# A change to a kernel

A Trainium2 kernel in raw Bass. Each change is traced through the code before it is run; then its result is given, and at the end why.

## The inputs

From the reference program:

~~~python
kernel_name = 'mk_conv_preact_d4_conv_nchw256_r4_baff97'
~~~

The reference program's inputs, by name, type and shape:

~~~text
x: float32 [32, 64, 28, 28]
L0_conv_fc1_w: float32 [16, 64]
L0_conv_fc2_w: float32 [256, 16]
L0_conv_fc2_b: float32 [256]
L0_conv_weight: float32 [4, 64, 64, 3, 3]
L1_conv_weight: float32 [64, 64, 3, 3]
L1_conv_w_scale: float32 [4]
L1_conv_ps_scale_p: float32 [4]
L1_conv_ps_scale_n: float32 [4]
L3_conv_w_proj: float32 [192, 64]
L3_conv_b_proj: float32 [192]
L3_conv_gn_w: float32 [64]
L3_conv_gn_b: float32 [64]
L3_conv_w_out: float32 [64, 64]
L3_conv_b_out: float32 [64]
~~~

## The kernel

This version passes the check below. Parts that the changes do not touch are left out, as marked.

~~~python
from contextlib import ExitStack
import numpy as np
import concourse.bass as bass
from concourse import mybir
B, C, H, W = 32, 64, 28, 28
T = H * W
NP = B // 2
HC = H // 2
CH = HC * W
BANK = 512
HID, KEXP = 16, 4
NG, GC = 4, 16
HP, WP = H + 2, W + 2
FLAT = HP * WP - 2
NH, DK = 4, 16
TT = 4 * W
NT = T // TT
NU = NT * NH
NW = NU // 2
DEN_ROWS = 28
EPS = 1e-5
MAGIC = 1.5 * 2.0**23
QN, QP, QW = -128.0, 127.0, 3.0
F32, BF16, F16 = mybir.dt.float32, mybir.dt.bfloat16, mybir.dt.float16
ALU = mybir.AluOpType
ACT = mybir.ActivationFunctionType
AX = mybir.AxisListType
FIELDS = [
# ... lines 29 to 34 left out
AT = {}
# ... lines 36 to 39 left out
PARAMS = _at
W0_COLS = KEXP * C * 9
W1_ROWS = GC * 3 * 2
W1_COLS = NG * 3 * 128
ROWS_HM, ROWS_L, ROWS_ALL = DK * 6, DK * 7, DK * 7 + 2
def build(nc, x_in, params, w0_in, w1_in, out):
    ctx = ExitStack()
    with ctx:
        def sb(name, shape, dt=F32):
            return ctx.enter_context(nc.sbuf_tensor(name, shape, dt))
        def sem(name):
            return ctx.enter_context(nc.semaphore(name))
        x = sb("x", [128, NP, T])
        par = sb("par", [128, PARAMS])
        def P(name, rows=128):
            return par[0:rows, AT[name][0]:AT[name][1]]
        bn = sb("bn", [128, 2, 6])
# ... lines 57 to 59 left out
        gmean = sb("gmean", [128, NP])
        grstd = sb("grstd", [128, NP])
# ... lines 62 to 70 left out
        ARENA = 134 * 1024 // 4
        arena = sb("arena", [128, ARENA])
        cut = [0]
        def part(shape, dt=F32):
            n = int(np.prod(shape[1:])) * mybir.dt.size(dt) // 4
            a = arena[0:shape[0], cut[0]:cut[0] + n]
            cut[0] += n
            assert cut[0] <= ARENA, cut[0]
            if dt is not F32:
                a = a.bitcast(dt)
            names = " ".join("abcde"[:len(shape) - 1])
            if len(shape) > 2:
                a = a.rearrange(f"p ({names}) -> p {names}", **dict(zip("abcde", shape[1:])))
            return a
        w0 = part([128, KEXP, C * 9])
        agg = part([128, C * 9])
        aggd = part([128, 9, 2, C])
        convw = [part([128, 9, 128]) for _ in range(2)]
        pad0 = [part([128, HP, WP]) for _ in range(2)]
        pooled = part([128, NP])
        hid = part([2 * HID, NP])
        logit = part([128, NP, KEXP])
        lmax = part([128, NP])
        prob = part([128, NP, KEXP])
        w1_raw = part([W1_ROWS, NG, 3, 128])
        split1 = [part([128, 2, HP * WP], F16) for _ in range(2)]
        shifted = [part([W1_ROWS, NG, HP * WP], F16) for _ in range(2)]
        xn1 = part([128, T])
# ... lines 99 to 137 left out
        ps = ctx.enter_context(nc.psum_tensor("ps", [128, 8, BANK], F32))
        def two(bank, cols=CH, rows=slice(0, 128)):
            return ps[rows, bank:bank + 2, 0:cols]
        def halves(a):
            return a.rearrange("p (c n) -> p c n", c=2)
        def xp(p):
            return x[:, bass.ds(p, 1), :].rearrange("p a t -> p (a t)")
        def col(a, p):
            return a[:, bass.ds(p, 1)]
        def lin(f, s0, i, per):
            return f(s0) if i is None else i * (f(s0 + per) - f(s0)) + f(s0)
# ... lines 149 to 156 left out
        s_var = sem("s_var")
        s_root = sem("s_root")
        s_l0v = sem("s_l0v")
        s_l0t = sem("s_l0t")
        s_l0s = sem("s_l0s")
        s_agg = sem("s_agg")
        s_aggt = sem("s_aggt")
        s_convw = sem("s_convw")
        s_pad = sem("s_pad")
        s_conv = sem("s_conv")
        s_added = sem("s_added")
        s_scales = sem("s_scales")
        s_prep = sem("s_prep")
        s_w1q = sem("s_w1q")
        s_xn1 = sem("s_xn1")
        s_hi = sem("s_hi")
        s_split = sem("s_split")
        s_shift = [sem(f"s_shift{n}") for n in range(2)]
        s_psum1 = sem("s_psum1")
# ... lines 176 to 203 left out
        s_passed = {e: sem(f"s_passed_{e}".replace(".", "_"))
                    for e in (nc.sync.engine, nc.gpsimd.engine, nc.vector.engine)}
        s_init = sem("s_init")
        block = ctx.enter_context(nc.Block())
        AHEAD = 8
        def has_qk(s):
            return s % 2 == 1 and (s + 3) // 2 < NP
        def has_v(s):
            return s % 2 == 0 and (s + 2) // 2 < NP
        def has_out(s):
            return s % 2 == 0 and s >= 2
        def has_max(s, v):
            return s + 1 + (v + AHEAD) // NU < B
        U_Q, U_K, U_V, U_OUT = 2, 5, 5, 18
        U_RECIP = 8, 16
        U_LAST = NU - AHEAD - 1
        U_MT = U_LAST + 1
        U_NEGM = U_MT + 2
# ... lines 222 to 234 left out
        FIRST = ["q", "k", "v", "mt", "q", "k"]
        def at_ring(s, what):
            return len(FIRST) + sum(len(list(ring(t))) for t in range(s)) + list(ring(s)).index(what)
        BANK_ACC, BANK_MAX, MAX_BANKS = 4, 5, 3
        def weighed(u):
            return (u - 3) // 2 if u % 2 else None
        U_ACC0 = 2 * (NT - 1) + 3
        def max_units(s, u=0):
            return NU + AHEAD + NU * s + u
        def n_qk(s):
            return 2 + sum(has_qk(t) for t in range(s))
        def n_v(s):
            return 1 + sum(has_v(t) for t in range(s))
        def n_out(s):
            return sum(has_out(t) for t in range(s))
        STACK_DMAS = 6 * NH
        def n_pool(s):
            return 9 * n_qk(s) + 2 * n_out(s)
        STEP_LOOP = 4, B // 4 - 2, 4
        PAIR_LOOP = 4, NP // 2 - 3, 2
        def l3_steps(step, eng):
            for s in range(4):
                step(s, None)
            with eng.Fori(0, STEP_LOOP[1]) as i:
                for j in range(4):
                    step(4 + j, i)
            for s in range(B - 4, B):
                step(s, None)
        def pair_steps(step, eng):
            for p in range(4):
                step(p, None)
            with eng.Fori(0, PAIR_LOOP[1]) as i:
                for j in range(2):
                    step(4 + j, i)
            for p in (NP - 2, NP - 1):
                step(p, None)
        def at_pair(p, i):
            return p if i is None else 2 * i + p
        def wait_apart(eng, semaphore, value):
            eng.wait_ge(semaphore, value)
            if not isinstance(value, int):
                eng.sem_inc(s_passed[eng.engine], 1)
        @block.sync
        def _(sp):
            sp.dma_start(par[:, :], params).then_inc(s_par, 16)
            x_dram = x_in.rearrange("(n i) c h w -> (i c) n (h w)", i=2)
            out_dram = out.rearrange("(n i) c h w -> (i c) n (h w)", i=2)
            for q in range(4):
                for i2 in range(2):
                    sp.dma_start(x[i2 * C:(i2 + 1) * C, 4 * q:4 * q + 4, :],
                                 x_in.rearrange("(n i) c h w -> i c n (h w)", i=2)[i2, :, 4 * q:4 * q + 4, :]
                                 ).then_inc(s_x[q], 16)
                if q == 0:
                    sp.dma_start(w0[:, :, :].rearrange("p k n -> p (k n)"), w0_in).then_inc(s_par, 16)
            sp.dma_start(w1_raw.rearrange("p g y n -> p (g y n)"), w1_in).then_inc(s_w1, 16)
            def shift_step(p, i):
                wait_apart(sp, s_split, lin(lambda q: q + 1, p, i, 2))
                for im in range(2):
                    if p >= 1:
                        wait_apart(sp, s_psum1, lin(lambda q: 8 * (q - 1) + 4 * im + 4, p, i, 2))
                    for g in range(NG):
                        for k in range(2):
                            src = split1[p % 2][im * C + g * GC:im * C + (g + 1) * GC, k, :]
                            over = bass.AP(src.tensor, src.offset, [list(src.ap)[0], [1, 3], [1, FLAT]])
                            sp.dma_start(shifted[im][k * 3 * GC:(k + 1) * 3 * GC, g, 0:FLAT],
                                         over).then_inc(s_shift[im], 16)
            pair_steps(shift_step, sp)
            def stack(im, s, i):
                to = (s + 3) % 4
                for h in range(NH):
                    r = im * C + h * DK
                    qp, kp = q_parts[r:r + DK, :, :], k_parts[r:r + DK, :, :]
                    for part in range(2):
                        rows = slice(part * 3 * DK, (part + 1) * 3 * DK)
                        sp.dma_start(qs[to][rows, h, :],
                                     qp[:, part:part + 1, :].to_broadcast([DK, 3, T])).then_inc(s_stack[im], 16)
                        sp.dma_start(ks[to][rows, h, :], kp[:, :, :]).then_inc(s_stack[im], 16)
                    sp.dma_start(qs[to][ROWS_HM:ROWS_L, h, :], qp[:, 2, :]).then_inc(s_stack[im], 16)
                    sp.dma_start(ks[to][ROWS_HM:ROWS_L, h, :], kp[:, 0, :]).then_inc(s_stack[im], 16)
            def minus_max(n, s, i):
                wait_apart(sp, s_negm, 1 if s < 0 else lin(lambda t: t + 2, s, i, 4))
                for k in range(2):
                    sp.dma_start(qs[n % 4][ROWS_L + k:ROWS_L + k + 1, :, :].rearrange("p h t -> p (h t)"),
                                 negm[:, k, :]).then_inc(s_mrow, 16)
            sp.wait_ge(s_ones, 1)
            sp.wait_ge(s_pool, 9)
            stack(0, -3, None)
            stack(1, -2, None)
            minus_max(0, -1, None)
            sp.wait_ge(s_pool, 18)
            stack(0, -1, None)
            def l3_dma(s, i):
                if s + 1 < B:
                    minus_max((s + 1) % 4, s, i)
                if has_qk(s):
                    wait_apart(sp, s_pool, lin(lambda t: n_pool(t) + 9, s, i, 4))
                    if s >= 1:
                        wait_apart(sp, s_s, lin(lambda t: NU * t, s, i, 4))
                    stack(0, s, i)
                if has_v(s):
                    if s >= 1:
                        wait_apart(sp, s_s, lin(lambda t: NU * t, s, i, 4))
                    stack(1, s, i)
                if s % 2 == 1 and s >= 3:
# ... lines 339 to 348 left out
        def _(pool):
            chain = [0]
            def link(ins):
                chain[0] += 1
                ins.then_inc(s_prep, 1)
                pool.wait_ge(s_prep, chain[0])
# ... lines 355 to 368 left out
            def low(p, i):
                pool.wait_ge(s_hi, lin(lambda q: q + 1, p, i, 2))
                nc.gpsimd.tensor_tensor(
                    split1[p % 2][:, 1, :].rearrange("p (y x) -> p y x", y=HP)[:, 1:1 + H, 1:1 + W],
                    xn1[:, :].rearrange("p (y x) -> p y x", y=H),
                    split1[p % 2][:, 0, :].rearrange("p (y x) -> p y x", y=HP)[:, 1:1 + H, 1:1 + W],
                    ALU.subtract).then_inc(s_split, 1)
# ... lines 376 to 400 left out
            def add_xs(p):
                nc.gpsimd.tensor_tensor(xp(p), xp(p), xs[:, :], ALU.add).then_inc(s_pool, 1)
# ... lines 403 to 408 left out
            def spread(img, n):
                wait_apart(pool, s_acc, n)
                pool.dma_start(den_packed[:, :], heads[img % 4][DK:128:2 * DK, :]).then_inc(s_packed, 16)
            def gather(n):
                wait_apart(pool, s_recip, n)
                pool.dma_start(den_row[:, :], den_packed[:, :]).then_inc(s_row, 16)
            def fan_out(n16, before):
                wait_apart(pool, s_row, n16)
                if not isinstance(before, int) or before > 0:
                    wait_apart(pool, s_head, before)
                src = den_row[:, :]
                (row, _), (step, cols) = list(src.ap)
                pool.dma_start(den[:, :], bass.AP(src.tensor, src.offset, [[row, NH], [0, 2 * DK], [step, cols]])
                               ).then_inc(s_den, 16)
            def divide(img, n16):
                a = heads[img % 4][:, :]
                pool.wait_ge(s_den, n16)
                nc.gpsimd.tensor_tensor(a, a, den[:, :], ALU.mult).then_inc(s_head, 1)
            def l3_pool(s, i):
                num = lin(lambda t: t, s, i, 4)
# ... lines 429 to 449 left out
            def out_step(n, k, p):
                wait_apart(pool, s_gate, k)
                nc.gpsimd.tensor_tensor(xp(p), xp(p), proj[:, :], ALU.add).then_inc(s_pool, 1)
                nc.gpsimd.tensor_tensor(gate[:, :], proj[:, :], gate[:, :], ALU.mult).then_inc(s_pool, 1)
                wait_apart(pool, s_pool, n(2))
                nc.gpsimd.tensor_tensor(xp(p), xp(p), gate[:, :], ALU.add).then_inc(s_done, 1)
            l3_steps(l3_pool, pool)
            spread(B - 1, 2 * B)
# ... lines 458 to 462 left out
        def _(act):
            def roots(layer):
                act.wait_ge(s_var, layer + 1)
                nc.scalar.activation(root[:, :], tot[:, :], ACT.Sqrt).then_inc(s_root, 1)
            roots(0)
            act.wait_ge(s_l0v, 3)
            nc.scalar.activation(prob[:, :, :], logit[:, :, :], ACT.Exp).then_inc(s_l0s, 1)
            def l0(p, i):
                act.wait_ge(s_aggt, lin(lambda q: q + 1, p, i, 2))
                if p >= 2:
                    act.wait_ge(s_conv, lin(lambda q: 2 * (q - 1), p, i, 2))
                nc.scalar.activation(convw[p % 2][:, :, :].rearrange("p (b t) n -> p b (t n)", b=3),
                                     ps[:, 0:3, 0:3 * 128], ACT.Copy).then_inc(s_convw, 1)
            pair_steps(l0, act)
            roots(1)
            def l1(p, i):
                act.wait_ge(s_xn1, lin(lambda q: q + 1, p, i, 2))
                if p >= 2:
                    for n in range(2):
                        act.wait_ge(s_shift[n], lin(lambda q: 32 * NG * (q - 1), p, i, 2))
                nc.scalar.activation(
                    split1[p % 2][:, 0, :].rearrange("p (y x) -> p y x", y=HP)[:, 1:1 + H, 1:1 + W],
                    xn1[:, :].rearrange("p (y x) -> p y x", y=H), ACT.Copy).then_inc(s_hi, 1)
                if p >= 1:
                    quantise(p - 1, i)
            def quantise(p, i):
                for u in range(2 * NG):
                    act.wait_ge(s_psum1, lin(lambda q: 8 * q + u + 1, p, i, 2))
                    if 8 * p + u >= 4:
                        act.wait_ge(s_quant, lin(lambda q: 8 * q + u - 3, p, i, 2))
                    nc.scalar.activation(halves(rounded[u % 4]), two(2 * (u % 2)), ACT.Identity,
                                         bias=magic[:, 0:1], scale=ratio[:, u % NG:u % NG + 1]
                                         ).then_inc(s_round, 1)
# ... lines 496 to 499 left out
            def copy2(k, to, q, p, i):
                act.wait_ge(s_t2[k], lin(lambda r: r + q - p + 1, p, i, 2))
                for b, (t0, t1) in enumerate(((0, 4), (4, NT))):
                    nc.scalar.activation(
                        to[q % 2][:, t0:t1, :].rearrange("p t n -> p (t n)"),
                        ps[0:TT, 2 * k + b, 0:(t1 - t0) * 128], ACT.Copy).then_inc(s_e2[k], 1)
            def l2(p, i):
                copy2(0, x_t, p, p, i)
                if p >= 1:
                    copy2(2, row_t, p - 1, p, i)
# ... lines 510 to 513 left out
            def take_q(n, place):
                act.wait_ge(s_s, n + 1)
                nc.scalar.activation(halves(q32), two(2 * place), ACT.Identity, bias=q_bias[:, 0:1],
                                     scale=DK**0.5).then_inc(s_taken, 1)
            def take_k(n, place):
                act.wait_ge(s_s, n + 1)
                nc.scalar.activation(halves(k32), two(2 * place), ACT.Identity, bias=P("bk"),
                                     scale=1.0).then_inc(s_taken, 1)
            def take_v(n, place, a, b):
                act.wait_ge(s_s, n + 1)
                for k, (t0, t1) in enumerate(((0, 4), (4, NT))):
                    src = ps[0:TT, 2 * place + k, 0:(t1 - t0) * 128].rearrange(
                        "p (t i h d) -> p i t h d", i=2, h=NH, d=DK)
                    for im, to in enumerate((a, b)):
                        last = nc.scalar.activation(to[:, t0:t1, :, 0:DK], src[:, im], ACT.Copy)
                last.then_inc(s_taken, 1)
            def take_mt(n, place, img):
                act.wait_ge(s_s, n + 1)
                if not isinstance(img, int) or img > 0:
                    act.wait_ge(s_negm, img)
                nc.scalar.activation(neg32[:, :], ps[0:NU, 2 * place, 0:TT], ACT.Copy,
                                     scale=-1.0).then_inc(s_taken, 1)
            def take_out(n, place):
                act.wait_ge(s_s, n + 1)
                nc.scalar.activation(halves(proj), two(2 * place), ACT.Identity, bias=half_b_out[:, 0:1],
                                     scale=0.5).then_inc(s_taken, 1)
                act.wait_ge(s_taken, n + 1)
                nc.scalar.activation(gate[:, :], proj[:, :], ACT.Tanh).then_inc(s_gate, 1)
            def take_heads(img, c, pv):
                act.wait_ge(s_pv, pv)
                nc.scalar.activation(heads[img % 4][:, c * CH:(c + 1) * CH], ps[:, BANK_ACC, 0:CH],
                                     ACT.Copy).then_inc(s_acc, 1)
            act.wait_ge(s_ones, 1)
            act.wait_ge(s_init, 3)
            take_q(0, 0)
            take_k(1, 1)
            take_v(2, 0, vs[0], vs[1])
            take_mt(3, 1, 0)
            act.wait_ge(s_pool, 9)
            take_q(4, 0)
            take_k(5, 1)
            def l3(s, i):
                for what in ring(s):
# ... lines 557 to 571 left out
                    else:
# ... lines 573 to 576 left out
                        nc.scalar.activation(probs[w % 2][:, 2 * pair:2 * pair + 2, :],
                                             two(2 * place, rows=slice(0, TT)), ACT.Exp).then_inc(s_taken, 1)
                        if what == 1 and s >= 1:
                            take_heads(s - 1, 1, lin(lambda t: NW * t, s, i, 4))
# ... lines 581 to 588 left out
        def _(pe):
            def group_stats(layer, bank=7):
                pe.wait_ge(s_stat, 2 * layer + 1)
                nc.tensor.matmul(ps[:, bank, 0:NP], P("pair_mean"), chan[:, :],
                                 start=True, stop=True).then_inc(s_gmean, 1)
                pe.wait_ge(s_stat, 2 * layer + 2)
                nc.tensor.matmul(ps[:, bank, NP:2 * NP], P("pair_mean"), tot[:, :],
                                 start=True, stop=True).then_inc(s_gmean, 1)
            pe.wait_ge(s_par, 32)
            group_stats(0)
            pe.wait_ge(s_l0v, 1)
            nc.tensor.matmul(ps[0:2 * HID, 6, 0:NP], P("fc1"), pooled[:, :], start=True, stop=True).then_inc(s_l0t, 1)
            pe.wait_ge(s_l0v, 2)
            for k in range(KEXP):
                last = nc.tensor.matmul(ps[:, 5, k * NP:(k + 1) * NP],
                                        P("fc2", 2 * HID)[:, k * 128:(k + 1) * 128],
                                        hid[:, :], start=True, stop=True)
            last.then_inc(s_l0t, 1)
            def l0_transpose(p, i):
                pe.wait_ge(s_agg, lin(lambda q: q + 1, p, i, 2))
                if p >= 1:
                    pe.wait_ge(s_convw, lin(lambda q: q, p, i, 2))
                for t in range(9):
                    last = nc.tensor.transpose(ps[:, t // 3, (t % 3) * 128:(t % 3 + 1) * 128],
                                               aggd[:, t, :, :].rearrange("p a b -> p (a b)"), P("ident"))
                last.then_inc(s_aggt, 1)
            def l0(p, i):
                if p == 0:
                    l0_transpose(0, None)
                pe.wait_ge(s_convw, lin(lambda q: q + 1, p, i, 2))
                pe.wait_ge(s_pad, lin(lambda q: q + 1, p, i, 2))
                for c in range(2):
                    bank = 3 + 2 * (p % 2) + c
                    if p >= 2:
                        pe.wait_ge(s_added, lin(lambda q: 2 * (q - 2) + c + 1, p, i, 2))
                    for t in range(9):
                        y, z = t // 3 + c * HC, t % 3
                        last = nc.tensor.matmul(ps[:, bank, 0:CH], convw[p % 2][:, t, :],
                                                pad0[p % 2][:, y:y + HC, z:z + W],
                                                start=(t == 0), stop=(t == 8))
                    last.then_inc(s_conv, 1)
                    if c == 0 and p + 1 < NP:
                        l0_transpose(p + 1, i)
            pair_steps(l0, pe)
            group_stats(1)
            pe.wait_ge(s_w1q, 1)
            def l1_conv(p, i):
                for im in range(2):
                    pe.wait_ge(s_shift[im], lin(lambda q: 32 * NG * (q + 1), p, i, 2))
                    for g in range(NG):
                        u = NG * im + g
# ... lines 640 to 663 left out
            def l1(p, i):
                l1_conv(p, i)
                if p >= 1:
                    l1_sum(p - 1, i)
# ... lines 668 to 670 left out
            def step2(k, q, p, i):
                def at(n, m=1):
                    return lin(lambda r: m * (r + q - p) + n, p, i, 2)
                b = q % 2
                if k == 0:
                    pe.wait_ge(s_xn2, at(1))
                    if q >= 1:
                        pe.wait_ge(s_e2[0], at(0, 2))
# ... lines 679 to 694 left out
                        last = nc.tensor.transpose(ps[0:TT, bank, n * 128:(n + 1) * 128], src, P("ident"))
# ... lines 696 to 700 left out
            def l2(p, i):
                step2(0, p, p, i)
                if p >= 1:
                    step2(2, p - 1, p, i)
                step2(1, p, p, i)
                if p >= 1:
                    step2(3, p - 1, p, i)
# ... lines 708 to 729 left out
            def max_t(place):
                nc.tensor.transpose(ps[0:NU, 2 * place, 0:TT], mx_all[:, :],
                                    P("ident", TT)[:, 0:TT]).then_inc(s_s, 1)
            def qk_product(name, place):
                for c in range(2):
                    last = nc.tensor.matmul(ps[:, 2 * place + c, 0:CH], P(name), xs[:, c * CH:(c + 1) * CH],
                                            start=True, stop=True)
                last.then_inc(s_s, 1)
            def v_product(place):
                for t in range(NT):
                    last = nc.tensor.matmul(ps[0:TT, 2 * place + t // 4, (t % 4) * 128:(t % 4 + 1) * 128],
                                            xs[:, t * TT:(t + 1) * TT], P("wv"), start=True, stop=True)
                last.then_inc(s_s, 1)
            def out_product(place, img):
                for c in range(2):
                    for im in range(2):
                        last = nc.tensor.matmul(ps[im * C:(im + 1) * C, 2 * place + c, 0:CH], P("w_out"),
                                                heads[(img + im) % 4][:, c * CH:(c + 1) * CH], start=True, stop=True)
                last.then_inc(s_s, 1)
            def scores(s, u, place):
                w, pair = divmod(u, 2)
                c, jt = divmod(w, NT)
                for j in range(2):
                    h = 2 * pair + j
                    last = nc.tensor.matmul(
                        ps[0:TT, 2 * place + j, 0:CH], ks[s % 4][0:ROWS_ALL, h, jt * TT:(jt + 1) * TT],
                        qs[s % 4][0:ROWS_ALL, h, c * CH:(c + 1) * CH], start=True, stop=True)
                last.then_inc(s_s, 1)
            def weigh(s, w):
                jt = w % NT
                for h in range(NH):
                    last = nc.tensor.matmul(ps[32 * h:32 * h + 32, BANK_ACC, 0:CH], vs[s % 4][:, jt, h, :],
                                            probs[w % 2][:, h, :], start=(jt == 0), stop=(jt == NT - 1),
                                            tile_position=(0, 32 * h))
                last.then_inc(s_pv, 1)
            def free_place(n):
                pe.wait_ge(s_taken, n - 1)
# ... lines 767 to 785 left out
                def weigh_now(u):
                    w = weighed(u)
                    if w == -1 and s >= 1:
                        weigh(s - 1, NW - 1)
                    elif w is not None and w >= 0:
                        if w == 0 and s >= 1 or w == NT:
                            pe.wait_ge(s_acc, lin(lambda t: 2 * t + w // NT, s, i, 4))
                        weigh(s, w)
# ... lines 794 to 829 left out
        def _(dve):
            v = nc.vector
            chain = [0, 0, None]
            def link(ins, apart=False):
                chain[0] += 1
                ins.then_inc(s_dve, 1)
                n = chain[0]
                n = n if chain[2] is None else chain[2] * chain[1] + n
                if apart:
                    wait_apart(dve, s_dve, n)
                else:
                    dve.wait_ge(s_dve, n)
            def stats(p):
                for c in range(2):
                    last = v.bn_stats(bn[:, c, :], halves(xp(p))[:, c, :])
                link(last, apart=True)
                link(v.bn_aggr(mv_pair[:, :], bn[:, :, :].rearrange("p a b -> p (a b)")))
                link(v.tensor_scalar(mv[:, bass.ds(p, 1), :].rearrange("p a b -> p (a b)"), mv_pair[:, :],
                                     1.0, None, ALU.mult))
            def group_stats(layer, mean, var, gm, gr, bank=7):
                v.tensor_copy(chan[:, :], mean).then_inc(s_stat, 1)
                dve.wait_ge(s_gmean, 2 * layer + 1)
                link(v.tensor_copy(gm[:, :], ps[:, bank, 0:NP]))
                link(v.tensor_tensor(dev[:, :], mean, gm[:, :], ALU.subtract))
                link(v.tensor_tensor(tot[:, :], dev[:, :], dev[:, :], ALU.mult))
                v.tensor_tensor(tot[:, :], tot[:, :], var, ALU.add).then_inc(s_stat, 1)
                dve.wait_ge(s_gmean, 2 * layer + 2)
                v.tensor_scalar(tot[:, :], ps[:, bank, NP:2 * NP], EPS, None, ALU.add).then_inc(s_var, 1)
                dve.wait_ge(s_root, layer + 1)
                link(v.reciprocal(tmp[:, :], root[:, :]))
# ... lines 860 to 862 left out
                link(v.reciprocal(gr[:, :], tmp[:, :]))
            def normalise(to, p, like=None):
                src = xp(p) if like is None else like(xp(p))
                return v.tensor_scalar(to, src, col(gmean, p), col(grstd, p), ALU.subtract, ALU.mult)
            def looped(step, eng_range, links):
                first, rounds, size = eng_range
                start, chain[1] = chain[0], links
                with dve.Fori(0, rounds) as i:
                    chain[2] = i
                    for j in range(size):
                        step(first + j, i)
                    assert chain[0] - start == links, chain[0] - start
                chain[0], chain[2] = start + links * rounds, None
            v.memset(aggd[:, :, :, :], 0.0).then_inc(s_init, 1)
            for b in pad0:
                last = v.memset(b[:, :, :], 0.0)
            last.then_inc(s_init, 1)
            dve.wait_ge(s_init, 2)
            for p in range(NP):
                if p % 4 == 0:
                    dve.wait_ge(s_x[p // 4], 32)
                stats(p)
            dve.wait_ge(s_par, 32)
            link(v.reciprocal(ratio[:, :], P("l1_sps")))
            v.reciprocal(inv_sw[:, :], P("l1_sw")).then_inc(s_scales, 1)
            link(v.tensor_tensor(ratio[:, :], ratio[:, :], P("l1_sw"), ALU.mult))
            link(v.tensor_scalar(sps[:, :], P("l1_sps"), P("l1_sign"), None, ALU.mult))
# ... lines 890 to 896 left out
            group_stats(0, mv[:, :, 0], mv[:, :, 1], gmean, grstd)
            v.tensor_tensor(pooled[:, :], dev[:, :], grstd[:, :], ALU.mult).then_inc(s_l0v, 1)
            dve.wait_ge(s_l0t, 1)
            v.tensor_scalar(hid[:, :], ps[0:2 * HID, 6, 0:NP], 0.0, None, ALU.max).then_inc(s_l0v, 1)
# ... lines 901 to 906 left out
            v.tensor_tensor(logit[:, :, :], logit[:, :, :],
                            lmax[:, :].unsqueeze(2).to_broadcast([128, NP, KEXP]), ALU.subtract).then_inc(s_l0v, 1)
            dve.wait_ge(s_l0s, 1)
            link(v.tensor_reduce(lmax[:, :], prob[:, :, :], AX.X, ALU.add))
            link(v.reciprocal(lmax[:, :], lmax[:, :]))
            link(v.tensor_tensor(prob[:, :, :], prob[:, :, :],
                                 lmax[:, :].unsqueeze(2).to_broadcast([128, NP, KEXP]), ALU.mult))
            def mix(p, i):
                pr = at_pair(p, i)
                def weight(k):
                    return prob[:, bass.ds(pr, 1), k]
                if p >= 1:
                    dve.wait_ge(s_agg, lin(lambda q: q, p, i, 2))
                link(v.tensor_scalar(agg[:, :], w0[:, 0, :], weight(0), None, ALU.mult))
                for k in (1, 2):
                    link(v.scalar_tensor_tensor(agg[:, :], w0[:, k, :], weight(k), agg[:, :], ALU.mult, ALU.add))
                if p >= 1:
                    dve.wait_ge(s_aggt, lin(lambda q: q, p, i, 2))
                for im in range(2):
                    r = slice(im * C, (im + 1) * C)
                    last = v.scalar_tensor_tensor(
                        aggd[r, :, im, :].rearrange("p t c -> p c t"),
                        w0[r, 3, :].rearrange("p (c t) -> p c t", t=9), prob[r, bass.ds(pr, 1), 3],
                        agg[r, :].rearrange("p (c t) -> p c t", t=9), ALU.mult, ALU.add)
                last.then_inc(s_agg, 1)
            def pad(p, i):
                if p >= 2:
                    dve.wait_ge(s_conv, lin(lambda q: 2 * (q - 1), p, i, 2))
                normalise(pad0[p % 2][:, 1:1 + H, 1:1 + W], at_pair(p, i),
                          lambda a: a.rearrange("p (y x) -> p y x", y=H)).then_inc(s_pad, 1)
            mix(0, None)
            pad(0, None)
            mix(1, None)
            pad(1, None)
            def l0(p, i):
                for c in range(2):
                    dve.wait_ge(s_conv, lin(lambda q: 2 * q + c + 1, p, i, 2))
                    xc = halves(xp(at_pair(p, i)))[:, c, :]
                    last = v.tensor_tensor(xc, xc, ps[:, 3 + 2 * (p % 2) + c, 0:CH], ALU.add)
                    last.then_inc(s_added, 1)
                wait_apart(dve, s_added, lin(lambda q: 2 * q + 2, p, i, 2))
                stats(at_pair(p, i))
                if p + 2 < NP:
                    mix(p + 2, i)
                    pad(p + 2, i)
# ... lines 952 to 956 left out
            group_stats(1, mv[:, :, 0], mv[:, :, 1], gmean, grstd)
            def norm1(pr, p, i):
                if p >= 0:
                    dve.wait_ge(s_split, lin(lambda q: q + 1, p, i, 2))
                normalise(xn1[:, :], pr).then_inc(s_xn1, 1)
            def l1(p, i):
                if p >= 1:
                    clip_sums(p - 1, i)
                if p + 1 < NP:
                    norm1(at_pair(p, i) + 1, p, i)
                if p >= 2:
                    add_sums(p - 2, i)
            def clip_sums(p, i):
                if p >= 2:
                    dve.wait_ge(s_sum, lin(lambda q: q - 1, p, i, 2))
                for u in range(2 * NG):
                    dve.wait_ge(s_round, lin(lambda q: 8 * q + u + 1, p, i, 2))
                    link(v.tensor_scalar(capped[:, :], rounded[u % 4][:, :], MAGIC, QP, ALU.subtract, ALU.min))
                    v.tensor_scalar(quant[2 * (p % 2) + u // NG][:, u % NG, :], capped[:, :], QN, None,
                                    ALU.max).then_inc(s_quant, 1)
                    dve.wait_ge(s_quant, lin(lambda q: 8 * q + u + 1, p, i, 2))
            def add_sums(p, i):
                pr = at_pair(p, i)
                dve.wait_ge(s_sum, lin(lambda q: q + 1, p, i, 2))
                v.tensor_tensor(halves(xp(pr)), halves(xp(pr)), two(4 + 2 * (p % 2)), ALU.add).then_inc(s_sumx, 1)
                wait_apart(dve, s_sumx, lin(lambda q: q + 1, p, i, 2))
                stats(pr)
# ... lines 984 to 993 left out
            def norm2(p, i):
                if p >= 2:
                    dve.wait_ge(s_t2[0], lin(lambda q: q - 1, p, i, 2))
                normalise(xn2[p % 2][:, :], at_pair(p, i)).then_inc(s_xn2, 1)
            def rows2(p, i):
                dve.wait_ge(s_t2[1], lin(lambda q: q + 1, p, i, 2))
                if p >= 2:
                    dve.wait_ge(s_t2[2], lin(lambda q: q - 1, p, i, 2))
                for b, (t0, t1) in enumerate(((0, 4), (4, NT))):
                    v.tensor_copy(
                        row_dct[p % 2].rearrange("p (v y) -> p y v", y=H)[:, 4 * t0:4 * t1, :],
                        ps[:, 2 + b, 0:(t1 - t0) * TT].rearrange("p (y v) -> p y v", v=W)).then_inc(s_v2[1], 1)
            def add2(pr, q, p, i):
                dve.wait_ge(s_t2[3], lin(lambda r: r + q - p + 1, p, i, 2))
                for b, (t0, t1) in enumerate(((0, 4), (4, NT))):
                    xc = xp(pr).rearrange("p (k v) -> p v k", v=W)[:, 4 * t0:4 * t1, :]
                    v.tensor_tensor(xc, xc, ps[:, 6 + b, 0:(t1 - t0) * TT].rearrange("p (v k) -> p v k", k=H),
                                    ALU.add).then_inc(s_v2[3], 1)
                wait_apart(dve, s_v2[3], lin(lambda r: 2 * (r + q - p + 1), p, i, 2))
                stats(pr)
            def l2(p, i):
                if p + 1 < NP:
                    norm2(p + 1, i)
                rows2(p, i)
                if p >= 1:
                    add2(at_pair(p, i) - 1, p - 1, p, i)
# ... lines 1020 to 1031 left out
            link(v.tensor_scalar(scale3[:, :], scale3[:, :], P("gn_w"), None, ALU.mult))
            link(v.tensor_tensor(shift3[:, :], shift3[:, :], scale3[:, :], ALU.mult))
            link(v.tensor_scalar(shift3[:, :], shift3[:, :], -1.0, P("gn_b"), ALU.mult, ALU.add))
            link(v.tensor_tensor(scale3[:, :], scale3[:, :], grstd[:, :], ALU.mult))
            link(v.tensor_tensor(tot[:, :], gmean[:, :], scale3[:, :], ALU.mult))
            link(v.tensor_tensor(shift3[:, :], shift3[:, :], tot[:, :], ALU.subtract))
            v.tensor_scalar(q_bias[:, :], P("bq"), DK**0.5, None, ALU.mult)
            dve.wait_ge(s_gmean, 11)
            v.tensor_scalar(half_b_out[:, :], ps[:, 6, 0:1], P("b_out"), 0.5, ALU.add, ALU.mult).then_inc(s_init, 1)
            dve.wait_ge(s_init, 3)
            def tokens(p):
                v.tensor_scalar(xs[:, :], xp(p), col(scale3, p), col(shift3, p), ALU.mult, ALU.add).then_inc(s_xs, 1)
            def take_max(img, v, u, m):
                for c in range(2):
                    dve.wait_ge(s_m, 2 * m + (c + 1))
                    scores = ps[0:TT, BANK_MAX + (2 * u + c) % MAX_BANKS, 0:CH]
                    nc.vector.tensor_reduce(mx[img % 2][:, c, v:v + 1], scores, AX.X, ALU.max).then_inc(s_mf, 1)
            def join_max(img, m):
                wait_apart(dve, s_mf, 2 * m)
                v.tensor_tensor(mx_all[:, :], mx[img % 2][:, 0, :], mx[img % 2][:, 1, :], ALU.max).then_inc(s_mx, 1)
            def split_max(n):
                dve.wait_ge(s_taken, n)
                link(v.tensor_copy(negm[:, 0, :], neg32[:, :]))
                v.tensor_tensor(negm[:, 1, :], neg32[:, :], negm[:, 0, :], ALU.subtract).then_inc(s_negm, 1)
            def reciprocals(n16):
                dve.wait_ge(s_packed, n16)
                v.reciprocal(den_packed[:, :], den_packed[:, :]).then_inc(s_recip, 1)
# ... lines 1059 to 1094 left out
def pack(a):
    f = np.float32
    par = np.zeros((128, PARAMS), f)
    def put(name, value, rows=slice(0, 128)):
        par[rows, AT[name][0]:AT[name][1]] = value
    def diag2(m):
        z = np.zeros((2 * m.shape[0], 2 * m.shape[1]), f)
        z[:m.shape[0], :m.shape[1]] = m
        z[m.shape[0]:, m.shape[1]:] = m
        return z
    put("ident", np.eye(128, dtype=f))
    put("pair_mean", np.kron(np.eye(64, dtype=f), np.full((2, 2), 0.5, f)))
    put("fold", np.tile(np.eye(64, dtype=f), (2, 1)))
# ... lines 1108 to 1115 left out
    put("fc2_b", np.tile(a["L0_conv_fc2_b"].reshape(KEXP, C).T, (2, 1)))
# ... lines 1117 to 1125 left out
    put("bq", np.tile(b[:, 0].reshape(C), 2)[:, None])
    put("bk", np.tile(b[:, 1].reshape(C), 2)[:, None])
    bv = np.zeros((NH, 2 * DK), f)
    bv[:, :DK] = b[:, 2]
    put("bv", bv.reshape(128, 1))
    put("gn_w", np.tile(a["L3_conv_gn_w"], 2)[:, None])
    put("gn_b", np.tile(a["L3_conv_gn_b"], 2)[:, None])
    wo = np.zeros((NH, 2 * DK, C), f)
    wo[:, :DK] = a["L3_conv_w_out"].T.reshape(NH, DK, C)
    put("w_out", wo.reshape(128, C))
    put("b_out", np.tile(a["L3_conv_b_out"], 2)[:, None])
    w0 = a["L0_conv_weight"].transpose(1, 0, 2, 3, 4).reshape(C, W0_COLS)
    w0 = np.ascontiguousarray(np.tile(w0, (2, 1)))
    w1 = a["L1_conv_weight"].reshape(C, NG, GC, 3, 3).transpose(2, 4, 1, 3, 0)
    w1 = np.broadcast_to(w1[None, :, :, :, :, None, :], (2, GC, 3, NG, 3, 2, C))
    return par, w0, np.ascontiguousarray(w1).reshape(W1_ROWS, W1_COLS)
def kernel(**inputs):
    import concourse.bacc as bacc
    from concourse.bass_utils import run_bass_kernel_spmd
    a = {k: np.ascontiguousarray(v) for k, v in inputs.items()}
    par, w0, w1 = pack(a)
    arrays = {"x_in": a["x"], "par_in": par, "w0_in": w0, "w1_in": w1}
    nc = bacc.Bacc("TRN2", target_bir_lowering=False, num_devices=1)
    args = [nc.dram_tensor(n, v.shape, mybir.dt.from_np(v.dtype), kind="ExternalInput").ap()
            for n, v in arrays.items()]
    args.append(nc.dram_tensor("out", (B, C, H, W), F32, kind="ExternalOutput").ap())
# ... lines 1152 to 1155 left out
~~~

## The check

Each version is built for the chip and then run in the instruction-level simulator with its race detector on. The run must end, and the outputs must be finite and agree with the reference within bounds. A version can fail by a data race, a semaphore race, a deadlock, NaN or inf, wrong values, a read of memory that it has not written, or a refusal by the build. The simulator fills memory that was never written with NaN and refuses most reads of bytes that still belong to an earlier tile.

## Change 1, to the kernel above

~~~diff
--- before.py
+++ after.py
@@ -82,11 +82,12 @@
             if len(shape) > 2:
                 a = a.rearrange(f"p ({names}) -> p {names}", **dict(zip("abcde", shape[1:])))
             return a
-        w0 = part([128, KEXP, C * 9])
-        agg = part([128, C * 9])
-        aggd = part([128, 9, 2, C])
-        convw = [part([128, 9, 128]) for _ in range(2)]
-        pad0 = [part([128, HP, WP]) for _ in range(2)]
+        w0 = part([128, KEXP, 9 * C])
+        agg = [part([128, 9, C]) for _ in range(2)]
+        pair_w = [part([128, 3, 128]) for _ in range(2)]
+        last_w = [part([C, 3, 128]) for _ in range(2)]
+        PAD = HP * WP + 4
+        pads = [[part([128, PAD]) for _ in range(2)] for _ in range(2)]
         pooled = part([128, NP])
         hid = part([2 * HID, NP])
         logit = part([128, NP, KEXP])
@@ -163,6 +164,7 @@
         s_aggt = sem("s_aggt")
         s_convw = sem("s_convw")
         s_pad = sem("s_pad")
+        s_twin = sem("s_twin")
         s_conv = sem("s_conv")
         s_added = sem("s_added")
         s_scales = sem("s_scales")
@@ -287,6 +289,12 @@
                 if q == 0:
                     sp.dma_start(w0[:, :, :].rearrange("p k n -> p (k n)"), w0_in).then_inc(s_par, 16)
             sp.dma_start(w1_raw.rearrange("p g y n -> p (g y n)"), w1_in).then_inc(s_w1, 16)
+            def twin_step(p, i):
+                first, second = pads[p % 2]
+                wait_apart(sp, s_pad, lin(lambda q: q + 1, p, i, 2))
+                sp.dma_start(first[C:2 * C, 0:HP * WP - 1], first[0:C, 1:HP * WP]).then_inc(s_twin, 16)
+                sp.dma_start(second[0:C, 1:HP * WP + 1], second[C:2 * C, 0:HP * WP]).then_inc(s_twin, 16)
+            pair_steps(twin_step, sp)
             def shift_step(p, i):
                 wait_apart(sp, s_split, lin(lambda q: q + 1, p, i, 2))
                 for im in range(2):
@@ -471,8 +479,9 @@
                 act.wait_ge(s_aggt, lin(lambda q: q + 1, p, i, 2))
                 if p >= 2:
                     act.wait_ge(s_conv, lin(lambda q: 2 * (q - 1), p, i, 2))
-                nc.scalar.activation(convw[p % 2][:, :, :].rearrange("p (b t) n -> p b (t n)", b=3),
-                                     ps[:, 0:3, 0:3 * 128], ACT.Copy).then_inc(s_convw, 1)
+                nc.scalar.activation(pair_w[p % 2].rearrange("p y n -> p (y n)"), ps[:, 0, 0:3 * 128], ACT.Copy)
+                nc.scalar.activation(last_w[p % 2].rearrange("p y n -> p (y n)"), ps[0:C, 1, 0:3 * 128],
+                                     ACT.Copy).then_inc(s_convw, 1)
             pair_steps(l0, act)
             roots(1)
             def l1(p, i):
@@ -544,7 +553,7 @@
                 nc.scalar.activation(heads[img % 4][:, c * CH:(c + 1) * CH], ps[:, BANK_ACC, 0:CH],
                                      ACT.Copy).then_inc(s_acc, 1)
             act.wait_ge(s_ones, 1)
-            act.wait_ge(s_init, 3)
+            act.wait_ge(s_init, 2)
             take_q(0, 0)
             take_k(1, 1)
             take_v(2, 0, vs[0], vs[1])
@@ -608,24 +617,31 @@
                 pe.wait_ge(s_agg, lin(lambda q: q + 1, p, i, 2))
                 if p >= 1:
                     pe.wait_ge(s_convw, lin(lambda q: q, p, i, 2))
-                for t in range(9):
-                    last = nc.tensor.transpose(ps[:, t // 3, (t % 3) * 128:(t % 3 + 1) * 128],
-                                               aggd[:, t, :, :].rearrange("p a b -> p (a b)"), P("ident"))
+                for y in range(3):
+                    n = slice(y * 128, (y + 1) * 128)
+                    nc.tensor.transpose(ps[:, 0, n],
+                                        agg[p % 2][:, 3 * y:3 * y + 2, :].rearrange("p t i -> p (t i)"), P("ident"))
+                    last = nc.tensor.transpose(ps[0:C, 1, n], agg[p % 2][:, 3 * y + 2, :], P("ident"))
                 last.then_inc(s_aggt, 1)
             def l0(p, i):
                 if p == 0:
                     l0_transpose(0, None)
                 pe.wait_ge(s_convw, lin(lambda q: q + 1, p, i, 2))
-                pe.wait_ge(s_pad, lin(lambda q: q + 1, p, i, 2))
+                pe.wait_ge(s_twin, lin(lambda q: 32 * (q + 1), p, i, 2))
                 for c in range(2):
                     bank = 3 + 2 * (p % 2) + c
                     if p >= 2:
                         pe.wait_ge(s_added, lin(lambda q: 2 * (q - 2) + c + 1, p, i, 2))
-                    for t in range(9):
-                        y, z = t // 3 + c * HC, t % 3
-                        last = nc.tensor.matmul(ps[:, bank, 0:CH], convw[p % 2][:, t, :],
-                                                pad0[p % 2][:, y:y + HC, z:z + W],
-                                                start=(t == 0), stop=(t == 8))
+                    for y in range(3):
+                        for single in range(2):
+                            for im in range(2):
+                                rows = slice(0, C if single else 128)
+                                w = (last_w if single else pair_w)[p % 2][:, y, im * C:(im + 1) * C]
+                                at = (y + c * HC) * WP + 2 * single + im
+                                rhs = pads[p % 2][im][rows, at:at + HC * WP].rearrange(
+                                    "p (y x) -> p y x", x=WP)[:, :, 0:W]
+                                last = nc.tensor.matmul(ps[im * C:(im + 1) * C, bank, 0:CH], w, rhs,
+                                                        start=(y == 0 and not single), stop=(y == 2 and single == 1))
                     last.then_inc(s_conv, 1)
                     if c == 0 and p + 1 < NP:
                         l0_transpose(p + 1, i)
@@ -873,11 +889,11 @@
                         step(first + j, i)
                     assert chain[0] - start == links, chain[0] - start
                 chain[0], chain[2] = start + links * rounds, None
-            v.memset(aggd[:, :, :, :], 0.0).then_inc(s_init, 1)
-            for b in pad0:
-                last = v.memset(b[:, :, :], 0.0)
+            for pair in pads:
+                for b in pair:
+                    last = v.memset(b[:, :], 0.0)
             last.then_inc(s_init, 1)
-            dve.wait_ge(s_init, 2)
+            dve.wait_ge(s_init, 1)
             for p in range(NP):
                 if p % 4 == 0:
                     dve.wait_ge(s_x[p // 4], 32)
@@ -913,27 +929,28 @@
                                  lmax[:, :].unsqueeze(2).to_broadcast([128, NP, KEXP]), ALU.mult))
             def mix(p, i):
                 pr = at_pair(p, i)
+                a = agg[p % 2].rearrange("p t i -> p (t i)")
                 def weight(k):
                     return prob[:, bass.ds(pr, 1), k]
-                if p >= 1:
-                    dve.wait_ge(s_agg, lin(lambda q: q, p, i, 2))
-                link(v.tensor_scalar(agg[:, :], w0[:, 0, :], weight(0), None, ALU.mult))
-                for k in (1, 2):
-                    link(v.scalar_tensor_tensor(agg[:, :], w0[:, k, :], weight(k), agg[:, :], ALU.mult, ALU.add))
-                if p >= 1:
-                    dve.wait_ge(s_aggt, lin(lambda q: q, p, i, 2))
-                for im in range(2):
-                    r = slice(im * C, (im + 1) * C)
-                    last = v.scalar_tensor_tensor(
-                        aggd[r, :, im, :].rearrange("p t c -> p c t"),
-                        w0[r, 3, :].rearrange("p (c t) -> p c t", t=9), prob[r, bass.ds(pr, 1), 3],
-                        agg[r, :].rearrange("p (c t) -> p c t", t=9), ALU.mult, ALU.add)
+                if p >= 2:
+                    dve.wait_ge(s_aggt, lin(lambda q: q - 1, p, i, 2))
+                link(v.tensor_scalar(a, w0[:, 0, :], weight(0), None, ALU.mult))
+                for k in range(1, KEXP):
+                    last = v.scalar_tensor_tensor(a, w0[:, k, :], weight(k), a, ALU.mult, ALU.add)
+                    if k < KEXP - 1:
+                        link(last)
                 last.then_inc(s_agg, 1)
             def pad(p, i):
                 if p >= 2:
                     dve.wait_ge(s_conv, lin(lambda q: 2 * (q - 1), p, i, 2))
-                normalise(pad0[p % 2][:, 1:1 + H, 1:1 + W], at_pair(p, i),
-                          lambda a: a.rearrange("p (y x) -> p y x", y=H)).then_inc(s_pad, 1)
+                pr = at_pair(p, i)
+                for im in range(2):
+                    r = slice(im * C, (im + 1) * C)
+                    last = v.tensor_scalar(
+                        pads[p % 2][im][r, 0:HP * WP].rearrange("p (y x) -> p y x", y=HP)[:, 1:1 + H, 1:1 + W],
+                        xp(pr)[r, :].rearrange("p (y x) -> p y x", y=H), col(gmean, pr)[r, :],
+                        col(grstd, pr)[r, :], ALU.subtract, ALU.mult)
+                last.then_inc(s_pad, 1)
             mix(0, None)
             pad(0, None)
             mix(1, None)
@@ -1038,7 +1055,7 @@
             v.tensor_scalar(q_bias[:, :], P("bq"), DK**0.5, None, ALU.mult)
             dve.wait_ge(s_gmean, 11)
             v.tensor_scalar(half_b_out[:, :], ps[:, 6, 0:1], P("b_out"), 0.5, ALU.add, ALU.mult).then_inc(s_init, 1)
-            dve.wait_ge(s_init, 3)
+            dve.wait_ge(s_init, 2)
             def tokens(p):
                 v.tensor_scalar(xs[:, :], xp(p), col(scale3, p), col(shift3, p), ALU.mult, ALU.add).then_inc(s_xs, 1)
             def take_max(img, v, u, m):
@@ -1134,7 +1151,7 @@
     wo[:, :DK] = a["L3_conv_w_out"].T.reshape(NH, DK, C)
     put("w_out", wo.reshape(128, C))
     put("b_out", np.tile(a["L3_conv_b_out"], 2)[:, None])
-    w0 = a["L0_conv_weight"].transpose(1, 0, 2, 3, 4).reshape(C, W0_COLS)
+    w0 = a["L0_conv_weight"].transpose(1, 0, 3, 4, 2).reshape(C, W0_COLS)
     w0 = np.ascontiguousarray(np.tile(w0, (2, 1)))
     w1 = a["L1_conv_weight"].reshape(C, NG, GC, 3, 3).transpose(2, 4, 1, 3, 0)
     w1 = np.broadcast_to(w1[None, :, :, :, :, None, :], (2, GC, 3, NG, 3, 2, C))
~~~

### Trace

1. The hunks in order:
- Arena: `agg` becomes two `[128, 9, C]`. `aggd`, `convw` and `pad0` give way to `pair_w` x2, `last_w` x2 (64 rows) and `pads` 2x2 of 904 words.
- New semaphore `s_twin`.
- SP: `twin_step`, two DMAs per pair, +16 each on `s_twin`.
- ACT: two copies out of banks 0 and 1, and the `s_init` wait drops from 3 to 2.
- PE: six transposes per pair. The conv becomes 12 matmuls per half and waits on `s_twin` instead of `s_pad`.
- DVE: memsets of four pads, `s_init` wait 2 to 1, `mix` and `pad` rewritten, later `s_init` wait 3 to 2.
- `pack`: `w0` columns ordered (ky, kx, in).

2. Arena space. Old: agg 576 + aggd 1152 + convw 2304 + pad0 1800 = 5832 words. New: 1152 + 768 + 768 + 3616 = 6304. Growth is 472 words, 1888 bytes per partition. Some later parts are left out, so the total cannot be formed.

3. Weights. `transpose(1, 0, 3, 4, 2)` gives out, expert, ky, kx, in, so `w0[:, k, :]` is (t i), matching `agg` as `p (t i)`. Transposing `agg[..., 3y:3y+2, :]`, 128 by 128, gives rows (tap 0 or 1, in) and columns (image, out). Tap 3y+2 is 128 by 64 and lands in `ps[0:C, 1, n]`. ACT reads just those regions: 384 columns of bank 0, and 64 rows of bank 1. No unwritten PSUM is read. The lhsT columns `im*C:(im+1)*C` select the image. These agree.

4. Pixels. `first` holds pad[f] in rows 0-63 and, from the DMA, pad[f+1] in rows 64-127. `second` holds pad[f] in rows 64-127 and pad[f-1] in rows 0-63. For im=0 the pair starts at base: taps 0 and 1. For im=1 it starts at base+1: rows 0-63 give pad[base], rows 64-127 give pad[base+1]. Single taps start at base+2 and base+3, both yielding pad[base+2]. The values are right.

5. Bounds. The largest start is (2+14)*30+3 = 483, the slice ends at 903, and PAD is 904. The last element used is 483+13*30+27 = 900, which the second DMA writes, since its destination is 1:901. For `first` the single tap ends at 899, inside the padded image. In bounds and written.

6. Does one group's start destroy the other in the shared bank? Image 0 writes partitions 0-63 and image 1 writes 64-127. The Trainium skill, in "PSUM — Partial Sum Buffer", limits the clear to the bank times the quadrants written, so groups in different quadrants are independent. Each image starts at y=0, single=0 and stops at y=2, single=1. The K=64 operands both start at partition 0. No clash.

7. Buffer reuse. `mix(2)` waits `s_aggt` at 1, so transpose 0 is done; `mix(6)` waits 5 and `mix(15)` waits 14. The last accumulation is covered by `s_agg`, on which PE waits. Links per mix were 1+2 = 3 and remain 1+2 = 3, so the `looped` assertion sees the same count. `pair_w[p%2]` is rewritten after `s_conv` reaches 2(p-1), and banks 0 and 1 after `s_convw` reaches p.

8. Pads reuse. `pad(2)` waits `s_conv` 2, meaning conv 0 is finished. That conv follows the `s_twin` wait, intended to cover the DMA reads. Twin DMA 2 waits `s_pad` 3, which follows that `s_conv` wait, so its destination is no longer read by conv 0. DVE and DMA write disjoint halves; the memsets precede through `s_init` 1. Everything here depends on the `s_twin` wait meaning what it says.

9. `s_init`: the memsets give 1 and `half_b_out` gives 2; the printed waits are 1, 2 and 2. They agree. SP finishes all sixteen twin steps before `shift_step`, and none needs a shift, so no cycle forms.

10. Does `s_twin` at 32(p+1) identify pair p? DVE runs `mix(0)`, `pad(0)`, `mix(1)`, `pad(1)`; no wait in `mix(1)` or `pad(1)` depends on PE, since both conditions start at p >= 2. SP therefore passes `s_pad` 1, issues two DMAs for pair 0, passes `s_pad` 2 and issues two for pair 1. SP never waits on `s_twin`. PE may still be waiting for 32 while all four are in flight.

11. Each DMA adds its 16 as separate engine completions. The Trainium skill, in "DMA: Bandwidth & Descriptors", warns that two DMAs in flight sharing a semaphore can satisfy a wait before the earlier one has landed, and that completion is not FIFO per issuing queue. With 30 counts from pair 0 and 2 from pair 1, the wait for 32 passes with parts of `pads[0]` stale. Being on the same SP queue does not close it.

12. Middle trip: `pad(6)` waits `s_conv` 10, conv 4 done. SP may then issue twin 6 while PE has not passed `s_twin` 192 for pair 5. Twin 6's increments can feed that wait. Last: `pad(15)` waits `s_conv` 28, conv 13 done, while PE may still be waiting for 480 for pair 14. The same hole recurs.

13. Does `s_shift` have this form? Its step for p >= 1 waits `s_psum1` at 8(p-1)+4im+4, after PE consumed the previous pair's count, so successive groups are separated. `twin_step` has no counterpart: its one wait, `s_pad`, comes from DVE, which runs one pair ahead of PE.

14. Weighing: layout, bounds, PSUM groups and buffer reuse hold. The `s_twin` wait for 32 can be met by increments from pair 0 or pair 1, already at the first conv. The missing order exists on every schedule, though stale data needs unlucky timing, since `mix(1)` usually outlasts a small DMA. A data race on `pads` is the consequence of the same fault, so the forecast is a semaphore race reported on `s_twin`. The doubt left is whether the detector credits same-queue DMA increments with an order.

Verdict before the run: it fails with a semaphore race (chance of passing: 20 in 100).

### Result

The version failed with a semaphore race.

~~~text
SemaphoreRace: SP (I-67) increments semaphore 120:s_twin from 32 to 48 and is not ordered after PE (I-3224)'s wait for it >= 32, which can be met by SP (I-64) (incremented it to 16), SP (I-65) (incremented it to 32) and also by SP (I-65) (incremented it to 32) and this update: on hardware the wait may pass after either.
~~~

## Trying a fix

Steps 10 and 11 found this. The message's 16 and 32 are pair 0's DMAs (I-64, I-65), 48 is pair 1's first (SP I-67), and PE's I-3224 waits for 32. The repair needs one `s_twin` per pad buffer, because `pad(p + 2)` already waits for conv p.

~~~diff
--- before.py
+++ after.py
@@ -165,5 +165,5 @@
         s_convw = sem("s_convw")
         s_pad = sem("s_pad")
-        s_twin = sem("s_twin")
+        s_twin = [sem(f"s_twin{n}") for n in range(2)]
         s_conv = sem("s_conv")
         s_added = sem("s_added")
@@ -293,6 +293,6 @@
                 first, second = pads[p % 2]
                 wait_apart(sp, s_pad, lin(lambda q: q + 1, p, i, 2))
-                sp.dma_start(first[C:2 * C, 0:HP * WP - 1], first[0:C, 1:HP * WP]).then_inc(s_twin, 16)
-                sp.dma_start(second[0:C, 1:HP * WP + 1], second[C:2 * C, 0:HP * WP]).then_inc(s_twin, 16)
+                sp.dma_start(first[C:2 * C, 0:HP * WP - 1], first[0:C, 1:HP * WP]).then_inc(s_twin[p % 2], 16)
+                sp.dma_start(second[0:C, 1:HP * WP + 1], second[C:2 * C, 0:HP * WP]).then_inc(s_twin[p % 2], 16)
             pair_steps(twin_step, sp)
             def shift_step(p, i):
@@ -628,5 +628,5 @@
                     l0_transpose(0, None)
                 pe.wait_ge(s_convw, lin(lambda q: q + 1, p, i, 2))
-                pe.wait_ge(s_twin, lin(lambda q: 32 * (q + 1), p, i, 2))
+                pe.wait_ge(s_twin[p % 2], lin(lambda q: 32 * (q // 2 + 1), p, i, 2))
                 for c in range(2):
                     bank = 3 + 2 * (p % 2) + c
~~~

The next increment on the semaphore of pair p comes from twin p+2, after `s_pad` p+3, hence after `s_conv` 2(p+1) and after PE's wait for pair p. The counts are 32 for pairs 0 and 1, 64 for pairs 2 and 3, 96 plus 32 per trip in the loop, and 256 for pairs 14 and 15. One more semaphore is needed. The first race may have hidden another fault, most likely in left-out lines or arena reuse, but the printed orders hold. Chance of passing: 85 in 100.

The patched version passed the check.

The run confirms that the patched version passes the check; it was not run on a chip. The patch cures the fault: two pairs in flight no longer share a count, and the wait for the full sum of a pair's DMAs remains. It adds no wait and keeps the overlap of neighbouring pairs and the whole change. It costs one more semaphore. The forecast's caution about left-out lines named a risk that did not show.

## Why change 1 failed

The deciding rule is in the Trainium skill's "DMA: Bandwidth & Descriptors": each 16 is made of separate completions, so a later DMA in flight can fill the count of an earlier one. Before the change PE waited on `s_pad`, which DVE's compute instructions raise by 1 in order, so running one pair ahead did no harm.

A chip would be exposed too: the page reports stale partitions on trn2 from this pattern. This kernel on a chip is not run.

The trace in hindsight. The forecast was right. Steps 10 and 11 decided it and hold. Step 12's values recount correctly: 192 for pair 5 and 480 for pair 14, with `pad(6)` at `s_conv` 10 and `pad(15)` at 28. Step 13 rests partly on left-out lines, since the increments of `s_psum1` are not printed. In step 14, "`mix(1)` usually outlasts a small DMA" is a guess, not run. The result settles its doubt: issue from one queue did not give the increments the order that the wait needs.

To carry over. When a wait moves from a compute engine's semaphore to one raised by DMAs, check that the next group's DMAs on that semaphore cannot be issued until either the waiter has passed or the DMAs that it counts have landed. If they can, add such an order, or give each group in flight its own semaphore and trace what orders its reuse.
